# Two residual layers over images: normalised feed-forward, then gated exponential mixing

A Trainium2 kernel in raw Bass, and a series of changes to it. Each change is traced through the code, then its result is given.

The kernel takes four images of 128 channels by 16384 pixels, kept in two halves of `xs` that alternate by image. Layer 0 treats each image as 32 tiles of 512 pixels in a software pipeline: a `step` call works on up to seven tiles at lags 0 to 6, with matmuls and transposes on the tensor engine, activations on the scalar engine, powers, squares and adds on the pool engine, and statistics and sums on the vector engine. Layer 1 then runs over the 16 tile pairs of a finished image in `pair_steps`, at lags 0 to 2, while the sync engine loads and stores chunks. Eight PSUM banks are shared by many products. Each engine runs its own instruction stream, and semaphore counts order the streams against each other and, but for matmuls that accumulate into one bank, order dependent instructions within one engine.

## The inputs

The reference program's inputs, by name, type and shape:

~~~text
x: float32 [4, 128, 128, 128]
L0_conv_ln0_g: float32 [128]
L0_conv_ln0_b: float32 [128]
L0_conv_ln1_g: float32 [128]
L0_conv_ln1_b: float32 [128]
L0_conv_ln2_g: float32 [128]
L0_conv_ln2_b: float32 [128]
L0_conv_W_out: float32 [128, 128]
L0_conv_W_whiten: float32 [128, 128]
L0_conv_W_key: float32 [512, 128]
L0_conv_W_recep: float32 [128, 128]
L0_conv_W_value: float32 [128, 512]
L1_conv_Wq: float32 [64, 128]
L1_conv_Wk: float32 [64, 128]
L1_conv_Wv: float32 [64, 128]
L1_conv_B: float32 [64, 64]
L1_conv_Wm: float32 [128, 64]
~~~

## The kernel

This version passes the check below.

~~~python
from contextlib import ExitStack
import numpy as np
import concourse.bass as bass
from concourse import mybir
F32 = mybir.dt.float32
F32R = mybir.dt.float32r
ALU = mybir.AluOpType
ACT = mybir.ActivationFunctionType
C = 128
IMAGES = 4
PIXELS = 128 * 128
TILE = 512
TILES = PIXELS // TILE
ALL = IMAGES * TILES
PIECES = TILE // C
HID = 512
HJ = HID // C
IC = C // 2
PAIRS = TILES // 2
GROUP = C // 32
EPS = 1e-5
CHUNKS = 8
CHUNK = PIXELS // CHUNKS
LAG = 6
LAG_1 = 2
FILL_1 = 4
HEAD = LAG + 2
UNROLL = 3
LOOPS = (TILES - HEAD) // UNROLL
AHEAD = TILES // LOOPS
assert HEAD + LOOPS * UNROLL == TILES and AHEAD * TILE == CHUNK
def piece(i):
    return slice(i * C, (i + 1) * C)
def preact_kernel(nc, x, consts, vecs, w_whiten, w_key_t, w_recep_t, w_value_t, w_out_t,
                  w_qkv_t, b_t, w_m_t, out):
    with ExitStack() as ctx:
        def sb(name, cols, dtype=F32):
            return ctx.enter_context(nc.sbuf_tensor(name, [C, cols], dtype))
        def sbs(names, cols):
            return [sb(n, cols) for n in names.split()]
        def sems(names):
            return [ctx.enter_context(nc.semaphore(n)) for n in names.split()]
        xs = sb("xs", 2 * PIXELS)
        cst = sb("cst", 2 * C)
        group_mean, ident = cst[:, piece(0)], cst[:, piece(1)]
        vec = sb("vec", 6)
        g0, b0, g1, b1, g2, b2 = (vec[:, i:i + 1] for i in range(6))
        vec_2 = sb("vec_2", 2)
        two_g0, two_b0 = vec_2[:, 0:1], vec_2[:, 1:2]
        whiten, recep_t, out_t, wm_t, exp_b = sbs("whiten recep_t out_t wm_t exp_b", C)
        key_t = sb("key_t", HID)
        value_t = sb("value_t", HJ * C)
        qkv_t = sb("qkv_t", 3 * IC)
        bt = sb("bt", IC)
        two_out_t = sb("two_out_t", C)
        raw_kr = sb("raw_kr", HID + C)
        wkr = sb("wkr", HID + C)
        wkr_hi, wkr_lo = sb("wkr_hi", HID + C, F32R), sb("wkr_lo", HID + C, F32R)
        bias_kr = sb("bias_kr", HJ + 1)
        half_bias_r = sb("half_bias_r", 1)
        gn_in, gn_out = sbs("gn_in gn_out", TILES * 6)
        gn_mv = sb("gn_mv", 2)
        gn_tmp = sb("gn_tmp", 5)
        gain_in, shift_in, gain_out, shift_out, scratch = sbs("gain_in shift_in gain_out shift_out scratch", 1)
        act_scratch = sb("act_scratch", 1)
        minus_half = sb("minus_half", PIECES)
        gx, t0, t0_kept, s, t1, th, ff = sbs("gx t0 t0_kept s t1 th ff", TILE)
        z_hi, z_lo = sb("z_hi", TILE, F32R), sb("z_lo", TILE, F32R)
        normed = sbs("normed0 normed1 normed2", TILE)
        kk = sb("kk", HJ * TILE)
        halves = sbs("halves0 halves1 halves2", PIECES * 6)
        total = sbs("total0 total1 total2", PIECES)
        apart, within, between = sbs("apart within between", PIECES)
        var = sbs("var0 var1 var2", PIECES)
        rstd = sbs("rstd0 rstd1 rstd2", PIECES)
        shift = sbs("shift0 shift1 shift2", PIECES)
        e, vs, qs, ev, rec, ratio, o = sbs("e vs qs ev rec ratio o", TILE)
        hx = sbs("hx0 hx1", TILE)
        ys = sbs("ys0 ys1", TILE)
        bank = [ctx.enter_context(nc.psum_tensor(f"bank{i}", [C, TILE], F32)) for i in range(8)]
        small = bank[7]
        k_bank, v_bank, q_bank, den_bank, num_bank = (bank[i] for i in (3, 4, 2, 7, 6))
        first_loaded = sems(" ".join(f"first_loaded{i}" for i in range(CHUNKS)))
        weights_loaded, x_loaded, stored = sems("weights_loaded x_loaded stored")
        consts_set, setup_pe, setup_dve, exp_b_ready, table_set = sems(
            "consts_set setup_pe setup_dve exp_b_ready table_set")
        gn_pe, gn_dve, gn_gain, in_stats, x1_stats = sems("gn_pe gn_dve gn_gain in_stats x1_stats")
        gx_ready, t0_ready, t0_kept_ready, silu_ready, t1_ready, acc_ready, z_hi_ready, z_lo_ready = sems(
            "gx_ready t0_ready t0_kept_ready silu_ready t1_ready acc_ready z_hi_ready z_lo_ready")
        pix_done = sems("pix0_done pix1_done pix2_done")
        halves_ready = sems("halves0_ready halves1_ready halves2_ready")
        apart_ready = sems("apart0_ready apart1_ready apart2_ready")
        between_ready = sems("between0_ready between1_ready between2_ready")
        var_ready = sems("var0_ready var1_ready var2_ready")
        rstd_ready = sems("rstd0_ready rstd1_ready rstd2_ready")
        shift_ready = sems("shift0_ready shift1_ready shift2_ready")
        normed_ready = sems("normed0_ready normed1_ready normed2_ready")
        back_done = sems("back0_done back1_done back2_done")
        w_done, k_done, r_done, v_done = sems("w_done k_done r_done v_done")
        relu_ready, k_ready, tanh_ready, ff_ready, x1_ready = sems("relu_ready k_ready tanh_ready ff_ready x1_ready")
        hx_ready, kb_done, vb_done, qb_done, den_done, num_done, ob_done = sems(
            "hx_ready kb_done vb_done qb_done den_done num_done ob_done")
        e_ready, vs_ready, qs_ready, ev_ready, rec_ready, ratio_ready, o_ready, ys_ready, y_ready = sems(
            "e_ready vs_ready qs_ready ev_ready rec_ready ratio_ready o_ready ys_ready y_ready")
        GN_DVE, GN_PE = 7, 2
        def norms_before(b, which):
            if which == 0:
                return max(2 * b - 1, 0) if isinstance(b, int) else b * 2 - 1
            if isinstance(b, int):
                return min(2 * b + 2, 2 * IMAGES - 1)
            return b * 2 + 2
        class Step:
            def __init__(self, b, t, loop=None, u=None, ahead=False, norm=None):
                self.b, self.t, self.loop, self.u, self.ahead = b, t, loop, u, ahead
                self.in_loop = loop is not None and not isinstance(loop, int)
                self.starts_layer_1 = loop is None and t == HEAD - 1 and not (isinstance(b, int) and b == 0)
                self.norm = norm or (None, None, None)
                self.g = b * TILES + t
            def on(self, lag):
                return not isinstance(self.g, int) or lag <= self.g < ALL + lag
            def n(self, lag):
                return self.g - lag
            def place(self, lag):
                if isinstance(self.t, int) and self.t < lag:
                    return self.b + 1, self.t - lag + TILES
                return self.b, self.t - lag
            def wait(self, eng, sem_, count, each=1):
                if isinstance(count, int):
                    if count <= 0:
                        return
                    count = min(count, ALL)
                eng.wait_ge(sem_, count * each)
        def tile_at(b, t):
            return xs[:, bass.ds((b % 2) * PIXELS + t * TILE, TILE)]
        def run(eng, whole_norm, step, layer_1):
            def loop(b, ahead):
                with eng.Fori(0, LOOPS - 1) as i:
                    for u in range(UNROLL):
                        step(Step(b, i * UNROLL + HEAD + u, i, u, ahead))
                for u in range(UNROLL):
                    norm = (b + 1, 0, u) if ahead and u > 0 else None
                    step(Step(b, TILES - UNROLL + u, LOOPS - 1, u, ahead, norm))
            def image(b, ahead):
                for t in range(HEAD):
                    step(Step(b, t, norm=(b - 1, 1, t - LAG + 2) if LAG - 1 <= t <= LAG else None))
                layer_1(b - 1)
                loop(b, ahead)
            whole_norm(0, 0)
            for t in range(HEAD):
                step(Step(0, t))
            loop(0, True)
            with eng.Fori(1, IMAGES - 1) as b:
                image(b, True)
            image(IMAGES - 1, False)
            for t in range(LAG):
                step(Step(IMAGES, t))
            whole_norm(IMAGES - 1, 1)
            layer_1(IMAGES - 1)
        def pair_steps(eng):
            yield from range(FILL_1)
            with eng.Fori(0, (PAIRS - FILL_1) // 2) as i:
                for u in range(2):
                    yield i * 2 + FILL_1 + u
            yield from range(PAIRS, PAIRS + LAG_1)
        def pair_on(p, lag):
            return not isinstance(p, int) or lag <= p < PAIRS + lag
        def pair_wait(eng, sem_, b, count, each=1):
            if not isinstance(count, int) or count > 0:
                eng.wait_ge(sem_, b * PAIRS * each + count)
        SETUP = 10
        block = ctx.enter_context(nc.Block())
        @block.sync
        def _(sp):
            def first_load(i):
                at = slice(i * CHUNK, (i + 1) * CHUNK)
                sp.dma_start(xs[:, at], x[0, :, at]).then_inc(first_loaded[i], 16)
            first_load(0)
            first_load(1)
            for dst, src in ((cst, consts), (vec, vecs), (whiten, w_whiten), (key_t, w_key_t), (recep_t, w_recep_t), (out_t, w_out_t),
                             (qkv_t, w_qkv_t), (bt, b_t), (wm_t, w_m_t)):
                sp.dma_start(dst[:, :], src).then_inc(weights_loaded, 16)
            sp.dma_start(value_t[:, :].rearrange("p (j c) -> p j c", j=HJ),
                         w_value_t.rearrange("(j p) c -> p j c", p=C)).then_inc(weights_loaded, 16)
            for i in range(2, CHUNKS):
                first_load(i)
            def columns(b, i):
                return xs[:, bass.ds((b % 2) * PIXELS + i * CHUNK, CHUNK)]
            def load(b, i):
                sp.dma_start(columns(b, i), x[b, :, bass.ts(i, CHUNK)]).then_inc(x_loaded, 16)
            def store(b, i):
                sp.wait_ge(y_ready, b * TILES + (i + 1) * (TILES // CHUNKS))
                sp.dma_start(out[b, :, bass.ts(i, CHUNK)], columns(b, i)).then_inc(stored, 16)
            load(1, 0)
            with sp.Fori(1, CHUNKS) as i:
                sp.wait_ge(x_loaded, i * 16)
                load(1, i)
            with sp.Fori(0, IMAGES - 2) as b:
                store(b, 0)
                with sp.Fori(1, CHUNKS) as i:
                    sp.wait_ge(stored, (b * CHUNKS + i) * 16)
                    sp.wait_ge(x_loaded, ((b + 1) * CHUNKS + i - 1) * 16)
                    load(b + 2, i - 1)
                    store(b, i)
                sp.wait_ge(stored, (b + 1) * CHUNKS * 16)
                sp.wait_ge(x_loaded, ((b + 2) * CHUNKS - 1) * 16)
                load(b + 2, CHUNKS - 1)
            with sp.Fori(IMAGES - 2, IMAGES) as b:
                with sp.Fori(0, CHUNKS) as i:
                    store(b, i)
            sp.wait_ge(stored, IMAGES * CHUNKS * 16)
        @block.tensor
        def _(pe):
            mm = nc.tensor.matmul
            def one(dst, lhs, rhs):
                return mm(dst, lhs, rhs, start=True, stop=True)
            def transpose_pieces(dst, src):
                for i in range(PIECES):
                    last = nc.tensor.transpose(dst[:, piece(i)], src[:, piece(i)], ident)
                return last
            pe.wait_ge(weights_loaded, 10 * 16)
            one(bank[0][:, :], whiten[:, :], key_t[:, :])
            one(bank[1][:, 0:C], whiten[:, :], recep_t[:, :]).then_inc(setup_pe, 1)
            pe.wait_ge(setup_dve, 4)
            for j in range(HJ + 1):
                last = one(bank[2][:, j:j + 1], raw_kr[:, piece(j)], b2)
            last.then_inc(setup_pe, 1)
            def group_norm(b, which, part):
                n = norms_before(b, which) * GN_DVE
                if part == 1:
                    pe.wait_ge(gn_dve, n + 1)
                    one(small[:, 0:1], group_mean, gn_mv[:, 0:1]).then_inc(gn_pe, 1)
                if part == 2:
                    pe.wait_ge(gn_dve, n + 5)
                    one(small[:, 1:2], group_mean, gn_tmp[:, 2:3]).then_inc(gn_pe, 1)
            def small_free(b, which, part):
                pe.wait_ge(gn_dve, norms_before(b, which) * GN_DVE + (3 if part == 1 else 6))
            def whole_norm(b, which):
                if which == 1:
                    pe.wait_ge(z_lo_ready, ALL)
                for part in (1, 2):
                    group_norm(b, which, part)
                    small_free(b, which, part)
                pe.wait_ge(setup_dve, SETUP)
            def step(st):
                def need(sem_, count):
                    st.wait(pe, sem_, count)
                n0, n1, n2, n3, n4 = (st.n(i) for i in range(5))
                norm_part = st.norm[2]
                def product(dst, w):
                    mm(dst, wkr_hi[:, w], z_hi[:, :], start=True, stop=False)
                    mm(dst, wkr_lo[:, w], z_hi[:, :], start=False, stop=False)
                    return mm(dst, wkr_hi[:, w], z_lo[:, :], start=False, stop=True)
                def keys(j):
                    if st.on(4):
                        if j == 0:
                            need(z_lo_ready, n4 + 1)
                        count = n4 * HJ + j - 1
                        if not isinstance(count, int) or count > 0:
                            pe.wait_ge(relu_ready, count)
                        product(bank[3 + j % 2][:, :], piece(j)).then_inc(k_done, 1)
                def values(j, lag):
                    if st.on(lag):
                        if j == 0:
                            need(ff_ready, st.n(lag))
                        pe.wait_ge(k_ready, st.n(lag) * HJ + j + 1)
                        mm(bank[5][:, :], value_t[:, piece(j)], kk[:, j * TILE:(j + 1) * TILE],
                           start=(j == 0), stop=(j == HJ - 1)).then_inc(v_done, 1)
                behind = st.u == 0 and not (isinstance(st.b, int) and st.b == 0)
                values(0, 5)
                values(1, 5)
                if behind:
                    pe.wait_ge(qs_ready, st.b * PAIRS)
                if st.on(3):
                    need(t1_ready, n3 + 1)
                    need(normed_ready[2], n3)
                    transpose_pieces(bank[2], t1).then_inc(pix_done[2], 1)
                if norm_part == 2:
                    need(z_lo_ready, n3)
                    group_norm(*st.norm)
                keys(0)
                if behind:
                    pe.wait_ge(ys_ready, st.b * TILES)
                if st.on(0):
                    need(gx_ready, n0 + 1)
                    need(normed_ready[0], n0)
                    transpose_pieces(bank[0], gx).then_inc(pix_done[0], 1)
                values(2, 5)
                if st.on(2):
                    need(normed_ready[1], n2 + 1)
                    need(t1_ready, n2)
                    transpose_pieces(bank[6], normed[1]).then_inc(back_done[1], 1)
                if st.on(1):
                    need(normed_ready[0], n1 + 1)
                    need(z_lo_ready, n3)
                    if norm_part == 2:
                        small_free(*st.norm)
                    transpose_pieces(bank[7], normed[0]).then_inc(back_done[0], 1)
                keys(1)
                values(3, 5)
                if st.on(4):
                    need(silu_ready, n2 + 1)
                    product(bank[6][:, :], piece(HJ)).then_inc(r_done, 1)
                if norm_part == 1:
                    need(t0_ready, n1 + 1)
                    group_norm(*st.norm)
                if st.on(1):
                    need(t0_ready, n1 + 1)
                    need(normed_ready[1], n1)
                    transpose_pieces(bank[1], t0).then_inc(pix_done[1], 1)
                keys(2)
                keys(3)
                if st.on(3):
                    need(normed_ready[2], n3 + 1)
                    need(t0_ready, n1 + 1)
                    if norm_part == 1:
                        small_free(*st.norm)
                    transpose_pieces(bank[7], normed[2]).then_inc(back_done[2], 1)
                if st.on(2):
                    need(silu_ready, n2 + 1)
                    need(tanh_ready, n4 + 1)
                    one(bank[6][:, :], two_out_t[:, :], s[:, :]).then_inc(w_done, 1)
            def layer_1(b):
                st = Step(b + 1, HEAD - 1) if not isinstance(b, int) or b < IMAGES - 1 else Step(IMAGES, LAG - 1)
                def need(sem_, count, each=1):
                    pair_wait(pe, sem_, b, count, each)
                def starts(p, lag):
                    return isinstance(p, int) and p == lag
                def project(dst, which):
                    w = qkv_t[:, which * IC:(which + 1) * IC]
                    one(dst[0:IC, :], w, hx[0][:, :])
                    return one(dst[IC:C, :], w, hx[1][:, :])
                for p in pair_steps(pe):
                    if pair_on(p, 0):
                        if starts(p, 0):
                            st.wait(pe, relu_ready, st.n(4) + 1, HJ)
                        need(hx_ready, (p + 1) * 2, 2)
                        need(e_ready, p)
                        project(k_bank, 1).then_inc(kb_done, 1)
                    if pair_on(p, 1):
                        if starts(p, 1):
                            st.wait(pe, t1_ready, st.n(2) + 1)
                        need(ev_ready, p)
                        need(ratio_ready, p - 1)
                        one(num_bank[:, :], exp_b[:, :], ev[:, :]).then_inc(num_done, 1)
                    if pair_on(p, 0):
                        need(vs_ready, p)
                        project(v_bank, 2).then_inc(vb_done, 1)
                        if starts(p, 0):
                            st.wait(pe, normed_ready[2], st.n(3) + 1)
                            st.wait(pe, z_lo_ready, st.n(3) + 1)
                        need(qs_ready, p)
                        project(q_bank, 0).then_inc(qb_done, 1)
                        need(e_ready, p + 1)
                        need(rec_ready, p)
                        one(den_bank[:, :], exp_b[:, :], e[:, :]).then_inc(den_done, 1)
                    if pair_on(p, 1):
                        if starts(p, 1):
                            st.wait(pe, normed_ready[0], st.n(0) + 1)
                            st.wait(pe, normed_ready[1], st.n(1) + 1)
                        need(o_ready, p)
                        for h in range(2):
                            need(ys_ready, (p - 2) * 2 + h + 1, 2)
                            half = slice(h * IC, (h + 1) * IC)
                            one(bank[h][:, :], wm_t[half, :], o[half, :]).then_inc(ob_done, 1)
            run(pe, whole_norm, step, layer_1)
        @block.scalar
        def _(act):
            f = nc.scalar.activation
            act.wait_ge(consts_set, 2)
            act.wait_ge(weights_loaded, 10 * 16)
            for h in range(2):
                q = slice(h * IC, (h + 1) * IC)
                last = f(exp_b[q, q], bt[q, :], ACT.Exp)
            last.then_inc(exp_b_ready, 1)
            act.wait_ge(setup_dve, SETUP)
            def set_table():
                f(act_scratch[:, :], minus_half[:, 0:1], ACT.Silu).then_inc(table_set, 1)
            set_table()
            def whole_norm(b, which):
                pass
            def shift_x(b, p):
                for h in range(2):
                    f(hx[h][:, :], tile_at(b, p * 2 + h), ACT.Identity, bias=shift_out[:, :],
                      scale=gain_out[:, :]).then_inc(hx_ready, 1)
            def step(st):
                def need(sem_, count, each=1):
                    st.wait(act, sem_, count, each)
                n0, n1, n2, n3, n4 = (st.n(i) for i in range(5))
                def relu(j):
                    if st.on(4):
                        count = (n4 - 1) * HJ + j + 1
                        if not isinstance(count, int) or count > 0:
                            act.wait_ge(v_done, count)
                        act.wait_ge(k_done, n4 * HJ + j + 1)
                        f(kk[:, j * TILE:(j + 1) * TILE], bank[3 + j % 2][:, :], ACT.Relu,
                          bias=bias_kr[:, j:j + 1]).then_inc(relu_ready, 1)
                def norm(i, lag):
                    if not st.on(lag):
                        return
                    n = st.n(lag)
                    need(shift_ready[i], n + 1)
                    need(back_done[i], n)
                    for q in range(PIECES):
                        last = f(normed[i][:, piece(q)], bank[i][:, piece(q)], ACT.Identity,
                                 bias=shift[i][:, q:q + 1], scale=rstd[i][:, q:q + 1])
                    last.then_inc(normed_ready[i], 1)
                if st.u == 0 and st.in_loop:
                    act.wait_ge(table_set, st.b * (LOOPS - 1) + st.loop + 1)
                    set_table()
                relu(0)
                if st.on(2):
                    need(back_done[1], n2 + 1)
                    need(w_done, n2)
                    f(s[:, :], bank[6][:, :], ACT.Silu, bias=b1, scale=g1).then_inc(silu_ready, 1)
                if st.on(1):
                    need(back_done[0], n1 + 1)
                    need(pix_done[1], n1)
                    need(t0_kept_ready, n1)
                    f(t0[:, :], bank[7][:, :], ACT.Identity, bias=two_b0, scale=two_g0).then_inc(t0_ready, 1)
                relu(1)
                norm(2, 3)
                if st.on(4):
                    need(r_done, n4 + 1)
                    need(ff_ready, n4)
                    f(th[:, :], bank[6][:, :], ACT.Tanh, bias=half_bias_r[:, :], scale=0.5).then_inc(tanh_ready, 1)
                relu(2)
                if st.on(3):
                    need(back_done[2], n3 + 1)
                    need(k_done, n3, HJ)
                    f(z_hi[:, :], bank[7][:, :], ACT.Copy).then_inc(z_hi_ready, 1)
                relu(3)
                if st.starts_layer_1:
                    act.wait_ge(gn_dve, (norms_before(st.b - 1, 1) + 1) * GN_DVE)
                    shift_x(st.b - 1, 0)
                norm(0, 0)
                norm(1, 1)
            def layer_1(b):
                last = isinstance(b, int) and b == IMAGES - 1
                if last:
                    act.wait_ge(gn_dve, (norms_before(b, 1) + 1) * GN_DVE)
                def need(sem_, count, each=1):
                    pair_wait(act, sem_, b, count, each)
                for p in pair_steps(act):
                    def copy_y(h):
                        need(ob_done, (p - 2) * 2 + h + 1, 2)
                        need(y_ready, (p - 3) * 2 + h + 1, 2)
                        f(ys[h][:, :], bank[h][:, :], ACT.Copy).then_inc(ys_ready, 1)
                    if pair_on(p, 0) and (last or not isinstance(p, int) or p):
                        need(qb_done, p)
                        shift_x(b, p)
                    if pair_on(p, 2):
                        copy_y(0)
                    if pair_on(p, 1):
                        need(qb_done, p)
                        need(o_ready, p - 1)
                        f(qs[:, :], q_bank[:, :], ACT.Copy).then_inc(qs_ready, 1)
                    if pair_on(p, 0):
                        need(kb_done, p + 1)
                        need(den_done, p)
                        need(ev_ready, p)
                        f(e[:, :], k_bank[:, :], ACT.Exp).then_inc(e_ready, 1)
                        need(vb_done, p + 1)
                        f(vs[:, :], v_bank[:, :], ACT.Copy).then_inc(vs_ready, 1)
                    if pair_on(p, 2):
                        copy_y(1)
            run(act, whole_norm, step, layer_1)
        @block.gpsimd
        def _(pool):
            tt = nc.gpsimd.tensor_tensor
            nc.gpsimd.memset(minus_half[:, :], -0.5).then_inc(consts_set, 1)
            nc.gpsimd.memset(exp_b[:, :], 0.0).then_inc(consts_set, 1)
            pool.wait_ge(consts_set, 2)
            def whole_norm(b, which):
                pool.wait_ge(gn_dve, norms_before(b, which) * GN_DVE + 6)
                gain = (gain_in, gain_out)[which]
                tt(gain[:, :], gn_tmp[:, 3:4], minus_half[:, 0:1], ALU.pow).then_inc(gn_gain, 1)
            def step(st):
                def need(sem_, count):
                    st.wait(pool, sem_, count)
                n3 = st.n(3)
                def square(j, lag):
                    if st.on(lag):
                        pool.wait_ge(relu_ready, st.n(lag) * HJ + j + 1)
                        k = kk[:, j * TILE:(j + 1) * TILE]
                        tt(k, k, k, ALU.mult).then_inc(k_ready, 1)
                def rsqrt(i, lag):
                    if st.on(lag):
                        need(var_ready[i], st.n(lag) + 1)
                        need(normed_ready[i], st.n(lag))
                        tt(rstd[i][:, :], var[i][:, :], minus_half[:, :], ALU.pow).then_inc(rstd_ready[i], 1)
                square(3, 5)
                if st.on(3):
                    need(t1_ready, n3 + 1)
                    acc = tile_at(*st.place(3))
                    tt(acc, acc, t1[:, :], ALU.add).then_inc(acc_ready, 1)
                rsqrt(2, 3)
                if st.norm[2] == 2:
                    whole_norm(*st.norm[:2])
                square(0, 4)
                rsqrt(0, 0)
                square(1, 4)
                rsqrt(1, 1)
                square(2, 4)
            def layer_1(b):
                def need(sem_, count, each=1):
                    pair_wait(pool, sem_, b, count, each)
                for p in pair_steps(pool):
                    def add_y(h):
                        need(ys_ready, (p - 2) * 2 + h + 1, 2)
                        y = tile_at(b, (p - 2) * 2 + h)
                        tt(y, y, ys[h][:, :], ALU.add).then_inc(y_ready, 1)
                    if pair_on(p, 2):
                        add_y(0)
                    if pair_on(p, 0):
                        need(vs_ready, p + 1)
                        need(e_ready, p + 1)
                        need(num_done, p)
                        tt(ev[:, :], e[:, :], vs[:, :], ALU.mult).then_inc(ev_ready, 1)
                    if pair_on(p, 2):
                        add_y(1)
            run(pool, whole_norm, step, layer_1)
        @block.vector
        def _(dve):
            v = nc.vector
            def first_stats(*chunks):
                for i in chunks:
                    dve.wait_ge(first_loaded[i], 16)
                    for t in range(i * TILES // CHUNKS, (i + 1) * TILES // CHUNKS):
                        v.bn_stats(gn_in[:, t * 6:(t + 1) * 6], xs[:, t * TILE:(t + 1) * TILE]).then_inc(in_stats, 1)
            first_stats(0, 1)
            dve.wait_ge(weights_loaded, 10 * 16)
            v.tensor_scalar(two_out_t[:, :], out_t[:, :], 2.0, None, ALU.mult).then_inc(setup_dve, 1)
            v.tensor_scalar(vec_2[:, :], vec[:, 0:2], 2.0, None, ALU.mult).then_inc(setup_dve, 1)
            first_stats(2)
            dve.wait_ge(setup_pe, 1)
            v.tensor_copy(raw_kr[:, 0:HID], bank[0][:, :]).then_inc(setup_dve, 1)
            v.tensor_copy(raw_kr[:, HID:HID + C], bank[1][:, 0:C]).then_inc(setup_dve, 1)
            dve.wait_ge(setup_dve, 4)
            v.tensor_scalar(wkr[:, :], raw_kr[:, :], g2, None, ALU.mult).then_inc(setup_dve, 1)
            first_stats(3)
            dve.wait_ge(setup_pe, 2)
            v.tensor_copy(bias_kr[:, :], bank[2][:, 0:HJ + 1]).then_inc(setup_dve, 1)
            v.tensor_scalar(half_bias_r[:, :], bank[2][:, HJ:HJ + 1], 0.5, None, ALU.mult).then_inc(setup_dve, 1)
            dve.wait_ge(setup_dve, 5)
            v.tensor_copy(wkr_hi[:, :], wkr[:, :]).then_inc(setup_dve, 1)
            first_stats(4)
            dve.wait_ge(setup_dve, 8)
            v.tensor_tensor(wkr_lo[:, :], wkr[:, :], wkr_hi[:, :], ALU.subtract).then_inc(setup_dve, 1)
            dve.wait_ge(exp_b_ready, 1)
            v.memset(scratch[:, :], 0.0).then_inc(setup_dve, 1)
            first_stats(5, 6, 7)
            def group_norm(b, which, part):
                n = norms_before(b, which)
                stats, gain, shift_ = (gn_in, gain_in, shift_in) if which == 0 else (gn_out, gain_out, shift_out)
                def done(k):
                    dve.wait_ge(gn_dve, n * GN_DVE + k)
                mean, channel_var = gn_mv[:, 0:1], gn_mv[:, 1:2]
                off, off2, about, group_var, group = (gn_tmp[:, i:i + 1] for i in range(5))
                if part == 0:
                    v.bn_aggr(gn_mv[:, :], stats[:, :]).then_inc(gn_dve, 1)
                elif part == 1:
                    dve.wait_ge(gn_pe, n * GN_PE + 1)
                    v.tensor_copy(group, small[:, 0:1]).then_inc(gn_dve, 1)
                    v.tensor_tensor(off, mean, small[:, 0:1], ALU.subtract).then_inc(gn_dve, 1)
                    done(3)
                    v.tensor_tensor(off2, off, off, ALU.mult).then_inc(gn_dve, 1)
                    done(4)
                    v.tensor_tensor(about, channel_var, off2, ALU.add).then_inc(gn_dve, 1)
                elif part == 2:
                    dve.wait_ge(gn_pe, n * GN_PE + 2)
                    v.tensor_scalar(group_var, small[:, 1:2], EPS, None, ALU.add).then_inc(gn_dve, 1)
                else:
                    dve.wait_ge(gn_gain, n + 1)
                    v.scalar_tensor_tensor(out=shift_[:, :], in0=group, scalar=-1.0, in1=gain[:, :],
                                           op0=ALU.mult, op1=ALU.mult).then_inc(gn_dve, 1)
                    done(7)
            def stats_taken(b, which):
                if which == 0:
                    dve.wait_ge(in_stats, (b + 1) * TILES)
                else:
                    dve.wait_ge(x1_stats, (b + 1) * TILES)
            def whole_norm(b, which):
                stats_taken(b, which)
                v.memset(scratch[:, :], 0.0)
                for part in range(4):
                    group_norm(b, which, part)
            def step(st):
                def need(sem_, count, each=1):
                    st.wait(dve, sem_, count, each)
                n0, n1, n2, n3, n4, n5, n6 = (st.n(i) for i in range(7))
                norm_b, norm_which, norm_part = st.norm
                def moments(i, lag, epsilon):
                    if not st.on(lag):
                        return
                    n = st.n(lag)
                    h = halves[i]
                    need(pix_done[i], n + 1)
                    for q in range(PIECES):
                        last = v.bn_stats(h[:, q * 6:(q + 1) * 6], bank[i][:, piece(q)])
                    last.then_inc(halves_ready[i], 1)
                    need(halves_ready[i], n + 1)
                    v.tensor_tensor(apart[:, :], h[:, 1::6], h[:, 4::6], ALU.subtract).then_inc(apart_ready[i], 1)
                    v.tensor_tensor(total[i][:, :], h[:, 1::6], h[:, 4::6], ALU.add)
                    v.scalar_tensor_tensor(out=within[:, :], in0=h[:, 2::6], scalar=C * epsilon, in1=h[:, 5::6],
                                           op0=ALU.add, op1=ALU.add)
                    need(apart_ready[i], n + 1)
                    v.scalar_tensor_tensor(out=between[:, :], in0=apart[:, :], scalar=0.25, in1=apart[:, :],
                                           op0=ALU.mult, op1=ALU.mult).then_inc(between_ready[i], 1)
                    need(between_ready[i], n + 1)
                    v.scalar_tensor_tensor(out=var[i][:, :], in0=within[:, :], scalar=1.0 / C, in1=between[:, :],
                                           op0=ALU.mult, op1=ALU.add).then_inc(var_ready[i], 1)
                def shifts(i, lag):
                    if st.on(lag):
                        need(rstd_ready[i], st.n(lag) + 1)
                        v.scalar_tensor_tensor(out=shift[i][:, :], in0=total[i][:, :], scalar=-0.5,
                                               in1=rstd[i][:, :], op0=ALU.mult, op1=ALU.mult)\
                         .then_inc(shift_ready[i], 1)
                def next_stats(k):
                    t = st.loop * AHEAD + k
                    v.bn_stats(gn_in[:, bass.ds(t * 6, 6)], tile_at(st.b + 1, t)).then_inc(in_stats, 1)
                early = norm_part == 1 and norm_which == 0
                if st.on(6):
                    need(x1_ready, n6 + 1)
                if st.ahead and early:
                    dve.wait_ge(x_loaded, (st.b * CHUNKS + st.loop + 1) * 16)
                if st.on(0):
                    need(pix_done[0], n0)
                    v.tensor_scalar(gx[:, :], tile_at(*st.place(0)), gain_in[:, :], shift_in[:, :],
                                    ALU.mult, ALU.add).then_inc(gx_ready, 1)
                elif st.on(6):
                    v.memset(scratch[:, :], 0.0)
                if st.on(6):
                    slot = st.place(6)[1]
                    v.bn_stats(gn_out[:, bass.ds(slot * 6, 6)], tile_at(*st.place(6))).then_inc(x1_stats, 1)
                if early:
                    next_stats(2)
                    next_stats(3)
                if st.on(2):
                    need(t0_ready, n2 + 1)
                    need(t1_ready, n2)
                    if norm_part == 1:
                        stats_taken(norm_b, norm_which)
                    v.tensor_copy(t0_kept[:, :], t0[:, :]).then_inc(t0_kept_ready, 1)
                if norm_part == 1:
                    group_norm(norm_b, norm_which, 0)
                if norm_part == 2:
                    group_norm(norm_b, norm_which, 2)
                moments(2, 3, 4 * EPS)
                moments(0, 0, EPS)
                if st.ahead:
                    dve.wait_ge(x_loaded, (st.b * CHUNKS + st.loop + 1) * 16)
                shifts(2, 3)
                if st.ahead and not norm_part:
                    next_stats(0 if st.u == 0 else st.u + 1)
                    if st.u == 0:
                        next_stats(1)
                if st.on(5):
                    need(v_done, n5 + 1, HJ)
                    need(tanh_ready, n5 + 1)
                    need(x1_ready, n5)
                    v.scalar_tensor_tensor(out=ff[:, :], in0=th[:, :], scalar=1.0, in1=bank[5][:, :],
                                           op0=ALU.add, op1=ALU.mult).then_inc(ff_ready, 1)
                if norm_part == 1:
                    group_norm(norm_b, norm_which, 1)
                shifts(0, 0)
                moments(1, 1, 4 * EPS)
                if st.on(5):
                    need(ff_ready, n5 + 1)
                    need(acc_ready, n5 + 1)
                    x1 = tile_at(*st.place(5))
                    v.tensor_tensor(x1, x1, ff[:, :], ALU.add).then_inc(x1_ready, 1)
                if st.on(3):
                    need(z_hi_ready, n3 + 1)
                    v.tensor_tensor(z_lo[:, :], bank[7][:, :], z_hi[:, :], ALU.subtract).then_inc(z_lo_ready, 1)
                if st.on(2):
                    need(w_done, n2 + 1)
                    need(t0_kept_ready, n2 + 1)
                    need(pix_done[2], n2)
                    need(acc_ready, n2)
                    v.tensor_tensor(t1[:, :], bank[6][:, :], t0_kept[:, :], ALU.add).then_inc(t1_ready, 1)
                shifts(1, 1)
                if norm_part == 2:
                    group_norm(norm_b, norm_which, 3)
            def layer_1(b):
                def need(sem_, count, each=1):
                    pair_wait(dve, sem_, b, count, each)
                for p in pair_steps(dve):
                    if pair_on(p, 1):
                        need(num_done, p)
                        need(rec_ready, p)
                        need(o_ready, p - 1)
                        v.tensor_tensor(ratio[:, :], rec[:, :], num_bank[:, :], ALU.mult).then_inc(ratio_ready, 1)
                        need(qs_ready, p)
                        need(ratio_ready, p)
                        need(ob_done, (p - 1) * 2, 2)
                        v.tensor_tensor(o[:, :], qs[:, :], ratio[:, :], ALU.mult).then_inc(o_ready, 1)
                    if pair_on(p, 0):
                        need(den_done, p + 1)
                        need(ratio_ready, p)
                        v.reciprocal(rec[:, :], den_bank[:, :]).then_inc(rec_ready, 1)
            run(dve, whole_norm, step, layer_1)
def kernel(**inputs):
    import concourse.bacc as bacc
    from concourse.bass_utils import run_bass_kernel_spmd
    a = {k: np.asarray(v) for k, v in inputs.items()}
    l0, l1 = "L0_conv_", "L1_conv_"
    n = np.arange(C)
    consts = np.concatenate([
        (n[:, None] // GROUP == n[None, :] // GROUP) / GROUP,
        np.eye(C),
    ], axis=1).astype(np.float32)
    arrays = {
        "x": a["x"].reshape(IMAGES, C, PIXELS),
        "consts": consts,
        "vecs": np.stack([a[l0 + v] for v in ("ln0_g", "ln0_b", "ln1_g", "ln1_b", "ln2_g", "ln2_b")], axis=1),
        "w_whiten": a[l0 + "W_whiten"],
        "w_key_t": a[l0 + "W_key"].T,
        "w_recep_t": a[l0 + "W_recep"].T,
        "w_value_t": a[l0 + "W_value"].T,
        "w_out_t": a[l0 + "W_out"].T,
        "w_qkv_t": np.concatenate([a[l1 + w].T for w in ("Wq", "Wk", "Wv")], axis=1),
        "b_t": np.concatenate([a[l1 + "B"].T] * 2, axis=0),
        "w_m_t": np.concatenate([a[l1 + "Wm"].T] * 2, axis=0),
    }
    arrays = {k: np.ascontiguousarray(v) for k, v in arrays.items()}
    nc = bacc.Bacc("TRN2", target_bir_lowering=False, num_devices=1)
    args = [nc.dram_tensor(k, v.shape, mybir.dt.from_np(v.dtype), kind="ExternalInput").ap()
            for k, v in arrays.items()]
    out = nc.dram_tensor("out", (IMAGES, C, PIXELS), F32, kind="ExternalOutput").ap()
    preact_kernel(nc, *args, out)
    r = run_bass_kernel_spmd(nc, [arrays], core_ids=[0])
    return r.results[0]["out"].reshape(IMAGES, C, 128, 128)
~~~

## The check

Each version is built for the chip and then run in the instruction-level simulator with its race detector on. The run must end, and the outputs must be finite and agree with the reference within bounds. A version can fail by a data race (a PSUM bank conflict among them), a semaphore race, a deadlock, NaN or inf, wrong values, a read of memory that it has not written, or a refusal by the build. The simulator fills memory that was never written with NaN and refuses most reads of bytes that still belong to an earlier tile.

## Change 1, to the kernel above

~~~diff
--- before.py
+++ after.py
@@ -548,7 +548,10 @@
             v.tensor_tensor(wkr_lo[:, :], wkr[:, :], wkr_hi[:, :], ALU.subtract).then_inc(setup_dve, 1)
             dve.wait_ge(exp_b_ready, 1)
             v.memset(scratch[:, :], 0.0).then_inc(setup_dve, 1)
-            first_stats(5, 6, 7)
+            for t in range(TILES):
+                if t % (TILES // CHUNKS) == 0:
+                    dve.wait_ge(first_loaded[t // (TILES // CHUNKS)], 16)
+                v.bn_stats(gn_in[:, t * 6:(t + 1) * 6], xs[:, t * TILE:(t + 1) * TILE]).then_inc(in_stats, 1)
             def group_norm(b, which, part):
                 n = norms_before(b, which)
                 stats, gain, shift_ = (gn_in, gain_in, shift_in) if which == 0 else (gn_out, gain_out, shift_out)
@@ -689,7 +692,7 @@
                         need(num_done, p)
                         need(rec_ready, p)
                         need(o_ready, p - 1)
-                        v.tensor_tensor(ratio[:, :], rec[:, :], num_bank[:, :], ALU.mult).then_inc(ratio_ready, 1)
+                        v.tensor_tensor(ratio[:, :], rec[:, :], bank[3][:, :], ALU.mult).then_inc(ratio_ready, 1)
                         need(qs_ready, p)
                         need(ratio_ready, p)
                         need(ob_done, (p - 1) * 2, 2)
@@ -697,7 +700,7 @@
                     if pair_on(p, 0):
                         need(den_done, p + 1)
                         need(ratio_ready, p)
-                        v.reciprocal(rec[:, :], den_bank[:, :]).then_inc(rec_ready, 1)
+                        v.reciprocal(rec[:, :], bank[2][:, :]).then_inc(rec_ready, 1)
             run(dve, whole_norm, step, layer_1)
 def kernel(**inputs):
     import concourse.bacc as bacc
~~~

The vector engine now ends its setup by taking `bn_stats` of all `TILES` tiles instead of chunks 5 to 7, and layer 1 reads `bank[3]` for `ratio` and `bank[2]` for `rec`. Two things are to be checked: whether `in_stats` still counts what `stats_taken` expects of it, and whether `ratio` and `rec` read the banks whose products signal `num_done` and `den_done`.

Setup has run `first_stats` on chunks 0 to 4, four tiles each, so `in_stats` stands at 20 and the new loop takes it to 52. `stats_taken(0, 0)` waits for 32, which the loop's twelfth tile supplies, so that wait no longer covers chunks 5 to 7.

Earlier still, the loop rewrites the `gn_in` columns of chunks 0 to 4. The engine's last wait on its own work is `dve.wait_ge(setup_dve, 8)`, met by the `wkr_hi` copy. Chunks 0 to 3 were first written before that copy; `first_stats(4)` stands after it and signals only `in_stats`. Neither `exp_b_ready` nor `first_loaded[4]` reports on it. The Trainium skill ("VectorE: DVE Perf Modes") says the drain between Vector ops is no data-visibility fence, so chunk 4's two writes race. They carry equal values, so a chip would lose nothing there.

`num_done` follows a product into `bank[6]`, `den_done` one into `bank[7]`; `bank[3]` and `bank[2]` hold K and Q projections. This second fault takes wrong values and leaves these reads unordered with the scalar engine's reads of the same banks, but setup precedes layer 1.

Verdict: it fails with a data race.

Result: the version failed with a data race.

~~~text
RaceCondition: Single-core race (core 0)
WRITE(gn_in) without proper synchronization with prior op WRITE(gn_in) which is DVE instruction #25, but this WRITE is only synchronized with DVE instructions through #24.
Prior Instruction I-8993 : DVE BNStats wait:S[first_loaded4]>=16 out=[dt.float32@gn_in_set+96:[[192, 128], [1, 6]]] in=[dt.float32@xs_set+8192:[[32768, 128], [1, 512]]]  update:S[in_stats]++1
Current Instruction I-9022 : DVE BNStats wait:S[first_loaded4]>=16 out=[dt.float32@gn_in_set+96:[[192, 128], [1, 6]]] in=[dt.float32@xs_set+8192:[[32768, 128], [1, 512]]]  update:S[in_stats]++1
~~~

## Change 2, to the kernel above

~~~diff
--- before.py
+++ after.py
@@ -24,6 +24,7 @@
 LAG = 6
 LAG_1 = 2
 FILL_1 = 4
+UNROLL_1 = 4
 HEAD = LAG + 2
 UNROLL = 3
 LOOPS = (TILES - HEAD) // UNROLL
@@ -158,9 +159,9 @@
             layer_1(IMAGES - 1)
         def pair_steps(eng):
             yield from range(FILL_1)
-            with eng.Fori(0, (PAIRS - FILL_1) // 2) as i:
-                for u in range(2):
-                    yield i * 2 + FILL_1 + u
+            with eng.Fori(0, (PAIRS - FILL_1) // UNROLL_1) as i:
+                for u in range(UNROLL_1):
+                    yield i * UNROLL_1 + FILL_1 + u
             yield from range(PAIRS, PAIRS + LAG_1)
         def pair_on(p, lag):
             return not isinstance(p, int) or lag <= p < PAIRS + lag
@@ -378,10 +379,9 @@
             set_table()
             def whole_norm(b, which):
                 pass
-            def shift_x(b, p):
-                for h in range(2):
-                    f(hx[h][:, :], tile_at(b, p * 2 + h), ACT.Identity, bias=shift_out[:, :],
-                      scale=gain_out[:, :]).then_inc(hx_ready, 1)
+            def shift_x(b, p, h):
+                f(hx[h][:, :], tile_at(b, p * 2 + h), ACT.Identity, bias=shift_out[:, :],
+                  scale=gain_out[:, :]).then_inc(hx_ready, 1)
             def step(st):
                 def need(sem_, count, each=1):
                     st.wait(act, sem_, count, each)
@@ -431,7 +431,8 @@
                 relu(3)
                 if st.starts_layer_1:
                     act.wait_ge(gn_dve, (norms_before(st.b - 1, 1) + 1) * GN_DVE)
-                    shift_x(st.b - 1, 0)
+                    for h in range(2):
+                        shift_x(st.b - 1, 0, h)
                 norm(0, 0)
                 norm(1, 1)
             def layer_1(b):
@@ -445,11 +446,14 @@
                         need(ob_done, (p - 2) * 2 + h + 1, 2)
                         need(y_ready, (p - 3) * 2 + h + 1, 2)
                         f(ys[h][:, :], bank[h][:, :], ACT.Copy).then_inc(ys_ready, 1)
-                    if pair_on(p, 0) and (last or not isinstance(p, int) or p):
+                    shifts_x = pair_on(p, 0) and (last or not isinstance(p, int) or p > 0)
+                    if shifts_x:
                         need(qb_done, p)
-                        shift_x(b, p)
+                        shift_x(b, p, 0)
                     if pair_on(p, 2):
                         copy_y(0)
+                    if shifts_x:
+                        shift_x(b, p, 1)
                     if pair_on(p, 1):
                         need(qb_done, p)
                         need(o_ready, p - 1)
@@ -505,19 +509,18 @@
                 def need(sem_, count, each=1):
                     pair_wait(pool, sem_, b, count, each)
                 for p in pair_steps(pool):
-                    def add_y(h):
-                        need(ys_ready, (p - 2) * 2 + h + 1, 2)
-                        y = tile_at(b, (p - 2) * 2 + h)
-                        tt(y, y, ys[h][:, :], ALU.add).then_inc(y_ready, 1)
-                    if pair_on(p, 2):
-                        add_y(0)
+                    def add_y(h, lag):
+                        if pair_on(p, lag):
+                            need(ys_ready, (p - lag) * 2 + h + 1, 2)
+                            y = tile_at(b, (p - lag) * 2 + h)
+                            tt(y, y, ys[h][:, :], ALU.add).then_inc(y_ready, 1)
+                    add_y(0, 2)
+                    add_y(1, 2)
                     if pair_on(p, 0):
                         need(vs_ready, p + 1)
                         need(e_ready, p + 1)
                         need(num_done, p)
                         tt(ev[:, :], e[:, :], vs[:, :], ALU.mult).then_inc(ev_ready, 1)
-                    if pair_on(p, 2):
-                        add_y(1)
             run(pool, whole_norm, step, layer_1)
         @block.vector
         def _(dve):
~~~

Layer 1's pair loop is unrolled by four, the scalar engine puts `copy_y(0)` between its two `shift_x` calls, and the pool engine does both `add_y` calls before computing `ev`. Two things are to be checked: whether `pair_steps` still yields every pair once in order, and whether the pool's wait on `ys_ready` before `ev` depends on nothing that needs that same `ev`.

`(PAIRS - FILL_1) // UNROLL_1` is 12 // 4 = 3 trips, and `i * UNROLL_1 + FILL_1 + u` runs from 4 to 15. With 0 to 3 before and 16, 17 after, each engine with a `layer_1` gets 18 steps in order. Both `shift_x` calls follow `need(qb_done, p)` and add one each, so `hx_ready` still grows by 2 per pair.

In pool step p, `add_y(1, 2)` waits for `ys_ready` 2p − 2, posted by `copy_y(1)` late in the scalar engine's step p. Ahead of it stand `e`, which waits for `ev_ready` p, and `vs`, which waits for `vb_done` p + 1. The tensor engine's way to that `vb_done` passes the `num_bank` product, which also waits for `ev_ready` p.

The copies' `ob_done` counts, up to 2p − 2, come from tensor step p − 1, and `y_ready` 2p − 4 from pool step p − 1. The `ev` of pair p makes `ev_ready` p + 1, and no wait in this chain asks for that count, so no circle closes.

Verdict: it passes the check.

Result: the version passed the check.

## Change 3, to the kernel above

~~~diff
--- before.py
+++ after.py
@@ -404,14 +404,11 @@
                         last = f(normed[i][:, piece(q)], bank[i][:, piece(q)], ACT.Identity,
                                  bias=shift[i][:, q:q + 1], scale=rstd[i][:, q:q + 1])
                     last.then_inc(normed_ready[i], 1)
-                if st.u == 0 and st.in_loop:
-                    act.wait_ge(table_set, st.b * (LOOPS - 1) + st.loop + 1)
-                    set_table()
-                relu(0)
                 if st.on(2):
                     need(back_done[1], n2 + 1)
                     need(w_done, n2)
                     f(s[:, :], bank[6][:, :], ACT.Silu, bias=b1, scale=g1).then_inc(silu_ready, 1)
+                relu(0)
                 if st.on(1):
                     need(back_done[0], n1 + 1)
                     need(pix_done[1], n1)
~~~

The scalar engine's step loses its `table_set` wait and repeated `set_table()`, and the Silu activation into `s` now comes before `relu(0)`. Two things are to be checked: whether the tensor engine can reach the awaited `back_done[1]` without that step's `relu(0)`, and whether every activation in the loop still runs with its table loaded once `set_table()` is gone.

Before `transpose_pieces(bank[6], normed[1])` the tensor engine's step holds `values` 0 to 2, `keys(0)` and the transposes into `bank[2]` and `bank[0]`. `keys(0)` waits for `relu_ready` 4·n4 − 1, and the `values` wait for squares of tile n4 − 1; both rest on the previous step's relus. `normed_ready[1]` n2 + 1 and `t1_ready` n2 are also the previous step's, and `gx_ready` n0 + 1 is posted near the top of the vector engine's step, behind no wait on this step's relus. The first wait on this step's `relu(0)` is in `keys(2)`, count 4·n4 + 1, which stands after the `back_done[1]` signal. So Silu can run first, and `relu(0)` then finds its `k_done` from `keys(0)` and its `v_done` from `values(0, 5)` already on the way.

`set_table()` writes `act_scratch`, which nothing reads, and `table_set` was awaited only by the removed line. The Trainium skill ("ScalarE: Activation LUTs") states that a compiler back-end pass puts a table load before every activation that needs one. Silu, Tanh and layer 1's Exp therefore get their tables without the call.

Verdict: it passes the check.

Result: the version passed the check.

## Change 4, to the kernel above

~~~diff
--- before.py
+++ after.py
@@ -429,25 +429,22 @@
                     need(k_done, n3, HJ)
                     f(z_hi[:, :], bank[7][:, :], ACT.Copy).then_inc(z_hi_ready, 1)
                 relu(3)
-                if st.starts_layer_1:
-                    act.wait_ge(gn_dve, (norms_before(st.b - 1, 1) + 1) * GN_DVE)
-                    shift_x(st.b - 1, 0)
                 norm(0, 0)
                 norm(1, 1)
             def layer_1(b):
-                last = isinstance(b, int) and b == IMAGES - 1
-                if last:
-                    act.wait_ge(gn_dve, (norms_before(b, 1) + 1) * GN_DVE)
+                act.wait_ge(gn_dve, (norms_before(b, 1) + 1) * GN_DVE)
                 def need(sem_, count, each=1):
                     pair_wait(act, sem_, b, count, each)
                 for p in pair_steps(act):
                     def copy_y(h):
                         need(ob_done, (p - 2) * 2 + h + 1, 2)
                         need(y_ready, (p - 3) * 2 + h + 1, 2)
-                        f(ys[h][:, :], bank[h][:, :], ACT.Copy).then_inc(ys_ready, 1)
-                    if pair_on(p, 0) and (last or not isinstance(p, int) or p):
+                        f(ys[h][:, :], bank[6 + h][:, :], ACT.Copy).then_inc(ys_ready, 1)
+                    if pair_on(p, 0):
                         need(qb_done, p)
-                        shift_x(b, p)
+                        for h in range(2):
+                            f(hx[h][:, :], tile_at(b, p * 2 + h), ACT.Identity, bias=shift_out[:, :],
+                              scale=gain_out[:, :]).then_inc(hx_ready, 1)
                     if pair_on(p, 2):
                         copy_y(0)
                     if pair_on(p, 1):
~~~

The scalar engine shifts pair 0 inside `layer_1` for every image, after a `gn_dve` wait there, instead of in the last head step, and `copy_y` reads `bank[6 + h]`. Two things are to be checked: whether `hx` for pair 0 is written with the right image's `gain_out` and `shift_out`, and whether `copy_y` reads the bank whose product signals `ob_done`.

Each norm adds `GN_DVE` = 7 to `gn_dve`, the seventh with the shift, for an output norm `shift_out`, which itself waits for the pool's `gain_out`. `norms_before(b, 1)` counts the norms ahead of image b's output norm, so the wait in `layer_1` covers exactly that norm. The next image's output norm comes after this layer. Pair 0 still adds 2 to `hx_ready`, so this place holds.

`ob_done` follows `one(bank[h][:, :], wm_t[half, :], o[half, :])`, whose result lies in `bank[0]` or `bank[1]`. `copy_y` now reads banks 6 and 7, which are `num_bank` and `den_bank`. At p = 2, `copy_y(0)` waits for the image's first `ob_done`, from tensor step 1. After that product the tensor engine has the `bank[1]` product, two K matmuls and step 2's `num_bank` product, which waits for `ev_ready` 2 and `ratio_ready` 1. Neither depends on `copy_y(0)`, and `copy_y(0)` waits for no such `num_done`.

The write and the read of bank 6 are thus unordered and may run at once, which the Trainium skill ("PSUM — Partial Sum Buffer") names a bank collision that can return wrong data.

Verdict: it fails with a data race.

Result: the version failed with a data race.

~~~text
PsumBankConflict: PSUM bank conflict (core 0): Activation READ(bank6) and the earlier PE WRITE(bank6) both use PSUM bank 6, partitions 0-31, and nothing orders them: the earlier instruction is PE instruction #1671 and engine Activation is only synchronized with PE instructions through #1667. Two engines may not access one 2048-byte PSUM bank within the same 32-partition quadrant at the same time, reads included and whether or not their bytes overlap (here partitions 0-127 on PE and 0-127 on Activation): the bank is one single-ported RAM per partition and the hardware does not arbitrate. On trn2 the NEFF runs to completion and NRT reports TRAINIUM_NC_ERROR_TYPE_PSUM_COLLISION (NRT_EXEC_COMPLETED_WITH_ERR, code 1004), a colliding read can return corrupted data and a colliding Activation or DVE write is mostly dropped; measured for every pairing of a PE write, an Activation read or write and a DVE read or write in one block, clean across quadrants and across banks. Order the two with a semaphore wait, or put them on different banks. (neuron-cc's scheduler fences such pairs, in a pass concourse does not run; Tile serializes the accesses to each PSUM bank.)
[cut]
~~~

## Change 5, on top of change 2

~~~diff
--- before.py
+++ after.py
@@ -159,9 +159,9 @@
             layer_1(IMAGES - 1)
         def pair_steps(eng):
             yield from range(FILL_1)
-            with eng.Fori(0, (PAIRS - FILL_1) // UNROLL_1) as i:
-                for u in range(UNROLL_1):
-                    yield i * UNROLL_1 + FILL_1 + u
+            with eng.Fori(0, (PAIRS - FILL_1) // 2) as i:
+                for u in range(2):
+                    yield i * 2 + FILL_1 + u
             yield from range(PAIRS, PAIRS + LAG_1)
         def pair_on(p, lag):
             return not isinstance(p, int) or lag <= p < PAIRS + lag
@@ -463,10 +463,11 @@
                         need(den_done, p)
                         need(ev_ready, p)
                         f(e[:, :], k_bank[:, :], ACT.Exp).then_inc(e_ready, 1)
+                    if pair_on(p, 2):
+                        copy_y(1)
+                    if pair_on(p, 0):
                         need(vb_done, p + 1)
                         f(vs[:, :], v_bank[:, :], ACT.Copy).then_inc(vs_ready, 1)
-                    if pair_on(p, 2):
-                        copy_y(1)
             run(act, whole_norm, step, layer_1)
         @block.gpsimd
         def _(pool):
~~~

Layer 1's pair loop goes back to two pairs per iteration, and the scalar engine runs `copy_y(1)` between writing `e` and copying `vs`. Two things are to be checked: whether the waits of `copy_y(1)` on `ob_done` and `y_ready` can be met before that pair's `vs_ready`, and whether `pair_steps` still yields each pair once and in order on every engine.

In the scalar engine's step p, `copy_y(1)` waits for `ob_done` 2p − 2 and `y_ready` 2p − 4. The first is signalled by the `bank[1]` product of tensor step p − 1. That step waits for `vs_ready` p − 1, for `ev_ready` p − 1, and for `o_ready` p − 1, which needs `qs_ready` p − 1 from the scalar engine's step p − 1.

The second comes from `add_y(1, 2)` in pool step p − 1, which stands before that step's `ev` and waits for `ys_ready` 2p − 4. The newest `ev` ahead of it in the pool's stream is pair p − 2's, which needs `vs_ready` p − 1. Pair p's `vs` makes count p + 1, so both waits can be met before it. `vs` itself still follows `need(ev_ready, p)` and `need(vb_done, p + 1)`.

`(PAIRS - FILL_1) // 2` is 6 trips of two, giving 4 to 15 between 0 to 3 and 16, 17. The four engines with a `layer_1` all draw from this generator, so their step numbers agree.

Verdict: it passes the check.

Result: the version passed the check.

## Change 6, on top of change 2

~~~diff
--- before.py
+++ after.py
@@ -463,10 +463,11 @@
                         need(den_done, p)
                         need(ev_ready, p)
                         f(e[:, :], k_bank[:, :], ACT.Exp).then_inc(e_ready, 1)
+                    if pair_on(p, 2):
+                        copy_y(1)
+                    if pair_on(p, 0):
                         need(vb_done, p + 1)
                         f(vs[:, :], v_bank[:, :], ACT.Copy).then_inc(vs_ready, 1)
-                    if pair_on(p, 2):
-                        copy_y(1)
             run(act, whole_norm, step, layer_1)
         @block.gpsimd
         def _(pool):
~~~

The scalar engine's layer 1 now runs `copy_y(1)` after writing `e` and before copying `v_bank` into `vs`, with the pair loop still unrolled by `UNROLL_1`. Two things are to be checked: whether `vs` is overwritten only after the pool has read its previous contents, and whether the `ob_done` and `y_ready` counts awaited by `copy_y(1)` can arrive without that pair's `vs_ready`.

The pool reads pair p − 1's `vs` in the `ev` product of its step p − 1, which brings `ev_ready` to p. The scalar engine's step p executes `need(ev_ready, p)` before `e`, and the `vs` copy stands later in the same stream, behind `copy_y(1)` and `need(vb_done, p + 1)`. The copy therefore cannot start while the old `vs` is still being read. Both separated blocks keep the condition `pair_on(p, 0)`, so `vs_ready` still grows by one per pair.

Take p = 5, counting from the image's base. `copy_y(1)` waits for `ob_done` 8 and `y_ready` 6. `ob_done` 8 is the `bank[1]` product of tensor step 4, which rests on `vs_ready` 4, `ev_ready` 4 and `o_ready` 4. `y_ready` 6 is `add_y(1, 2)` in pool step 4, placed before that step's `ev`; it waits for `ys_ready` 6 and stands behind pair 3's `ev`, which used `vs_ready` 4.

Pair 5's copy makes `vs_ready` 6, and neither chain asks for it. The pool's own step 5 adds wait for `ys_ready` 7 and 8, the second of which `copy_y(1)` now posts before `vs`.

Verdict: it passes the check.

Result: the version passed the check.
